# A change to a kernel

A Trainium2 kernel in Tile for eight cores. Each change is traced through the code before it is run; then its result is given, and at the end why.

## The inputs

From the reference program:

~~~python
kernel_name = 'mk_seq_postln_d1_jaxref_r8_995574'
_drawn_inputs = setup_float32
def setup_float32(seed: int=0):
    np.random.seed(seed)
    _w = jnp.asarray
    def _L0_attn_setup():
        import jax, jax.numpy as jnp
        import numpy as np
        B, S, DM = (2, 256, 256)
        H, KVH, HD = (16, 4, 128)
        REP = H // KVH
        ROPE_BASE = 10000.0
        EPS = 1e-06
        def _rope_tables(seq_len, dim):
            inv_freq = 1.0 / ROPE_BASE ** (jnp.arange(0, dim, 2, dtype=jnp.float32) / dim)
            t = jnp.arange(seq_len, dtype=jnp.float32)
            freqs = jnp.outer(t, inv_freq)
            emb = jnp.concatenate([freqs, freqs], -1)
            return (jnp.cos(emb), jnp.sin(emb))
        def _rotate_half(x):
            d = x.shape[-1] // 2
            return jnp.concatenate([-x[..., d:], x[..., :d]], axis=-1)
        key = jax.random.key(0)
        k0, k1, k2, k3, k4 = jax.random.split(key, 5)
        w = lambda k, o, i: jax.random.normal(k, (o, i), jnp.float32) * (1.0 / np.sqrt(i))
        return {'x': jax.random.normal(k0, (B, S, DM), jnp.float32), 'Wq': w(k1, H * HD, DM), 'Wk': w(k2, KVH * HD, DM), 'Wv': w(k3, KVH * HD, DM), 'Wo': w(k4, DM, H * HD)}
    _L0_attn_in = _L0_attn_setup()
    def _L0_ffn_setup():
        import jax, jax.numpy as jnp
        import numpy as np
        D_MODEL = 256
        HIDDEN = int(2 * D_MODEL * 4 / 3)
        def ternary_quant(w):
            s = jnp.mean(jnp.abs(w))
            q = jnp.clip(jnp.round(w / s), -1.0, 1.0) * s
            return w + jax.lax.stop_gradient(q - w)
        key = jax.random.key(0)
        k0, k1, k2, k3 = jax.random.split(key, 4)
        x = jax.random.normal(k0, (4, 512, D_MODEL), dtype=jnp.float32)
        std_in = 1.0 / np.sqrt(D_MODEL)
        std_h = 1.0 / np.sqrt(HIDDEN)
        w1 = jax.random.uniform(k1, (HIDDEN, D_MODEL), jnp.float32, -std_in, std_in)
        w3 = jax.random.uniform(k2, (HIDDEN, D_MODEL), jnp.float32, -std_in, std_in)
        w2 = jax.random.uniform(k3, (D_MODEL, HIDDEN), jnp.float32, -std_h, std_h)
        return {'x': x, 'w1': w1, 'w3': w3, 'w2': w2}
    _L0_ffn_in = _L0_ffn_setup()
    _d = {'L0_attn_x': _L0_attn_in['x'], 'L0_attn_Wq': _L0_attn_in['Wq'], 'L0_attn_Wk': _L0_attn_in['Wk'], 'L0_attn_Wv': _L0_attn_in['Wv'], 'L0_attn_Wo': _L0_attn_in['Wo'], 'L0_ffn_w1': _L0_ffn_in['w1'], 'L0_ffn_w3': _L0_ffn_in['w3'], 'L0_ffn_w2': _L0_ffn_in['w2']}
    _x0 = _d['L0_attn_x']
    _d['L0_attn_x'] = jax.random.normal(jax.random.fold_in(jax.random.key(0), 1), (1, 1024, 256), dtype=_x0.dtype)
    del _x0
    return _d
def setup_float32(seed=0):
    import zlib
    import numpy as np
    out = dict(_drawn_inputs(seed))
    spreads = {}
    factors = {}
    for name, (base, spread) in spreads.items():
        noise = np.random.default_rng([zlib.crc32(name.encode()), seed]).standard_normal(out[name].shape)
        drawn = base * np.exp(spread * noise) if base else spread * noise
        out[name] = jnp.asarray(drawn.astype(out[name].dtype))
    for name, factor in factors.items():
        out[name] = (out[name] * factor).astype(out[name].dtype)
    return out
def setup_inputs():
    return {k: jnp.asarray(v).astype(jnp.bfloat16) for k, v in setup_float32(0).items()}
~~~

## The kernel

This version passes the check below. Lines that stand in the diff are not repeated here, as marked.

~~~python
from contextlib import ExitStack
import ml_dtypes
import numpy as np
from concourse import bass, mybir
BF = mybir.dt.bfloat16
F32 = mybir.dt.float32
AF = mybir.ActivationFunctionType
ALU = mybir.AluOpType
AX = mybir.AxisListType
G = [list(range(8))]
# ... lines 11 to 16 stand in the diff
        "L0_attn_Wq": (HEADS, None),
        "L0_attn_Wk": (HEADS, None),
        "L0_attn_Wv": (HEADS, None),
        "L0_attn_Wo": (None, HEADS),
    }
def _tables():
    bf = ml_dtypes.bfloat16
    inv = 1.0 / 10000.0 ** (np.arange(0, 128, 2, dtype=np.float32) / 128.0)
    ang = np.arange(1024, dtype=np.float32)[None, :] * np.concatenate([inv, inv])[:, None].astype(np.float32)
    cs = np.stack([np.cos(ang), np.sin(ang)], 1)
    cs = cs.reshape(128, 2, 2, 512).transpose(2, 0, 1, 3)
    ident = np.eye(128, dtype=np.float32)
    rotT = np.zeros((128, 128), np.float32)
    for f in range(64):
        rotT[f + 64, f] = -1.0
        rotT[f, f + 64] = 1.0
    mask = np.triu(np.ones((128, 128), np.float32))
    consts = np.concatenate([ident, rotT, mask], 1)
    tab = np.zeros((128, 16), np.float32)
    tab[:, 0:8] = np.arange(8) % 2
    tab[:, 8:16] = 1.0
    tab[0:6, 15] = 0.0
    tab[WIN:, 8:16] = 0.0
    return np.ascontiguousarray(cs).astype(bf), consts.astype(bf), tab
def kernel(tc, ins, outs):
    nc = tc.nc
    x, Wq, Wk, Wv, Wo = (ins["L0_attn_" + n] for n in ("x", "Wq", "Wk", "Wv", "Wo"))
    w1, w3, w2 = (ins["L0_ffn_" + n] for n in ("w1", "w3", "w2"))
    out = outs[0]
    cs_np, consts_np, tab_np = _tables()
    cs_d = nc.inline_tensor(cs_np, "rope_cs")
    consts_d = nc.inline_tensor(consts_np, "mat_consts")
    tab_d = nc.inline_tensor(tab_np, "core_tab")
    with ExitStack() as st:
        pool = st.enter_context(tc.sbuf_pool(name="sbuf", bufs=1))
# ... lines 52 to 57 stand in the diff
        wqT = pool.tile([128, 2, 512], BF, name="wqT")
        woT = pool.tile([128, 4, 256], BF, name="woT")
        cs = pool.tile([128, 2, 512], BF, name="cs")
        con = pool.tile([128, 384], BF, name="con")
        tab = pool.tile([128, 16], F32, name="tab")
# ... lines 63 to 252 stand in the diff
            mv = wk.tile([128, 2], F32, name="mv")
            nc.vector.bn_aggr(out=mv[:], in_=st6[:])
            ve = wk.tile([128, 1], F32, name="ve")
            nc.vector.tensor_scalar(out=ve[:], in0=mv[:, 1:2], scalar1=1e-5, scalar2=None, op0=ALU.add)
            rs = wk.tile([128, 1], F32, name="rs")
            nc.gpsimd.tensor_tensor(out=rs[:], in0=ve[:], in1=mhalf[:], op=ALU.pow)
# ... lines 259 to 265 stand in the diff
            nc.tensor.matmul(zp[:], lhsT=ident, rhs=yall[:, bass.ds(pid_t % 2 + 2 * r, 1), :].rearrange("p o f -> p (o f)"), start=False, stop=r == 3)
        x1 = pool.tile([128, 256], F32, name="x1")
        x1b = pool.tile([128, 256], BF, name="x1b")
        layernorm(zp[:], x1b[:], x1[:])
        xtp = p1.tile([128, 2, 128], BF, name="ps_m")
        for k in range(2):
            nc.tensor.transpose(xtp[:, k, :], x1b[:, k * 128:(k + 1) * 128], ident)
        x1T = pool.tile([128, 2, 128], BF, name="x1T")
        nc.scalar.activation(out=x1T[:], in_=xtp[:], func=AF.Copy)
        gT = pool.tile([128, 6, 128], BF, name="gT")
        for b in range(2):
            h1 = pp.tile([128, 3, 128], F32, name="ps_blk")
            h3 = pp.tile([128, 3, 128], F32, name="ps_y")
            for i, hp in enumerate((h1, h3)):
                for j in range(3):
                    jj = b * 3 + j
                    for k in range(2):
                        nc.tensor.matmul(hp[:, j, :], lhsT=w13all[:, jj * 128:(jj + 1) * 128, i, k], rhs=x1T[:, k, :], start=k == 0, stop=k == 1)
            th = wk.tile([128, 3, 128], F32, name="th")
            nc.scalar.activation(out=th[:], in_=h1[:], func=AF.Tanh, scale=half[:, 0:1])
            sl_ = wk.tile([128, 3, 128], F32, name="sl_")
            nc.vector.scalar_tensor_tensor(out=sl_[:], in0=th[:], scalar=1.0, in1=h1[:], op0=ALU.add, op1=ALU.mult)
            nc.vector.tensor_tensor(out=gT[:, b * 3:b * 3 + 3, :], in0=sl_[:], in1=h3[:], op=ALU.mult)
        fp = p1.tile([128, 256], F32, name="ps_m")
        for j in range(6):
            nc.tensor.matmul(fp[:], lhsT=gT[:, j, :], rhs=w2all[:, :, j * 32:(j + 1) * 32], start=j == 0, stop=j == 5)
        z2 = pool.tile([128, 256], F32, name="z2")
        nc.vector.scalar_tensor_tensor(out=z2[:], in0=fp[:], scalar=fin[:], in1=x1[:], op0=ALU.mult, op1=ALU.add)
        xo = pool.tile([128, 256], BF, name="xo")
        layernorm(z2[:], xo[:])
        inc = cc.remote_dma_broadcast_einops(every[:], xo[:], remote_sem=sem_o, repeat="R p f -> S p R f")
        cc.wait_inc(sem_o, inc, acquire=[every[:]])
        ov = out[0].rearrange("(g h p) f -> p h g f", g=2, p=128)
        for g, eng in enumerate((nc.sync, nc.scalar)):
            eng.dma_start(out=ov[:, :, g, :], in_=every[:].rearrange("p (h g) f -> p h g f", g=2)[:, :, g, :])
~~~

## The check

Each version is built for the chip and then run in the instruction-level simulator with its race detector on. The run must end, and the outputs must be finite and agree with the reference within bounds. A version can fail by a data race, a semaphore race, a deadlock, NaN or inf, wrong values, a read of memory that it has not written, or a refusal by the build. The simulator fills memory that was never written with NaN and refuses most reads of bytes that still belong to an earlier tile. Tile gives a tile its slot at its first write; tiles of one tag take their slots in the order in which the code first writes them, while other ready work may be reordered; a deadlock over slots is found when the kernel is built.

## Change 1, to the kernel above

~~~diff
--- before.py
+++ after.py
@@ -11,6 +11,13 @@
 HEADS = ("core_a", "core_b")
 HID = 682
 WIN = 86
+ENG = {'Krawa': 'DVE', 'Krawb': 'DVE', 'WvE': 'ACT', 'mn1': 'DVE', 'yE1': 'DVE', 'ot2': 'DVE', 'oT2': 'DVE', 'mn3': 'DVE'}
+ORDER = """
+Kpb Kpa Krawb Kuwb Krawa Kyb Kuwa WqT Keb Wm WvT Kminb Kya WqA Kfb Wt Kea WqD WvE Ktb Kmina We P1 Kfa KtEb Vp Wab raw1
+Kta VE P0 uw1 P2 KtEa raw0 St raw2 uw0 Y1 Se Y0 e1 uw2 E1 P3 mn1 e0 f1 Sr raw3 mn0 run Y2 uw3 SC1 e2 S0 tps f0 S1 tot
+SC0 mk1 half Y3 mn2 mk0 AV1 e3 AV0 dr1 n0 mn3 ot1 n1 dr0 f3 t1 ot0 T1 f2 SC3 oT1 n2 T0 mk3 SC2 t2 oT0 WO1 mk2 t0 AV3 yE1
+Ew AV2 dr3 WO0 ot3 dr2 ot2 yE0 T3 oT3 T2 oT2 WO3 yE3 WO2 yE2
+"""
 def input_shard_spec():
     return {
         "L0_attn_x": (None, "hbm", None),
@@ -52,6 +59,7 @@
         wk = st.enter_context(tc.sbuf_pool(name="work", bufs=2))
         pp = st.enter_context(tc.psum_pool(name="ps", bufs=2))
         p1 = st.enter_context(tc.psum_pool(name="ps1", bufs=1))
+        st.enter_context(tc.manual_schedule())
         xT = pool.tile([128, 2, 512], BF, name="xT")
         wkT = pool.tile([128, 2, 128], BF, name="wkT")
         wvT = pool.tile([128, 2, 128], BF, name="wvT")
@@ -63,190 +71,302 @@
         xres = pool.tile([128, 256], BF, name="xres")
         w13n = pool.tile([96, 2, 256], BF, name="w13n")
         w2n = pool.tile([32, 8, 96], BF, name="w2n")
+        wvn = pool.tile([128, 256], BF, name="wvn")
+        wqn = pool.tile([128, 4, 256], BF, name="wqn")
+        zt = pool.tile([128, 512], BF, name="zt")
+        v = pool.tile([128, 4, 130], BF, name="v")
+        emine = pool.tile([128, 68], F32, name="emine")
+        ones = pool.tile([128, 128], F32, name="ones")
+        mhalf = pool.tile([128, 1], F32, name="mhalf")
+        ysend = pool.tile([128, 8, 256], BF, name="ysend")
+        act0 = pool.tile([128, 1], BF, name="act0")
         nc.sync.dma_start_transpose(out=xT[:], in_=x[0])
-        nc.scalar.dma_start_transpose(out=wkT[:], in_=Wk[:, :])
-        pid_g = nc.gpsimd.partition_id()
-        nc.gpsimd.dma_start(out=cs[:], in_=cs_d[bass.ds(pid_g % 2, 1)].rearrange("o p a t -> p (o a) t"))
+        nc.sync.dma_start_transpose(out=wkT[:], in_=Wk[:, :])
+        nc.sync.dma_start_transpose(out=woT[:], in_=Wo[:, :])
         nc.scalar.dma_start(out=con[:], in_=consts_d[:, :])
-        nc.sync.dma_start_transpose(out=wqT[:], in_=Wq[:, :])
-        nc.scalar.dma_start_transpose(out=wvT[:], in_=Wv[:, :])
-        nc.sync.dma_start_transpose(out=woT[:], in_=Wo[:, :])
-        zt = pool.tile([128, 512], BF, name="zt")
+        nc.scalar.dma_start(out=wqn[:], in_=Wq.rearrange("(h p) d -> p h d", p=128))
+        nc.scalar.dma_start(out=tab[:], in_=tab_d[:, :])
+        nc.scalar.dma_start(out=wvn[:], in_=Wv[:, :])
         nc.vector.memset(zt[:], 0.0)
         nc.vector.memset(w13n[64:96, :, :], 0.0)
         nc.vector.memset(w2n[:], 0.0)
-        v = pool.tile([128, 4, 130], BF, name="v")
         nc.vector.memset(v[:, :, 128:130], 1.0)
-        emine = pool.tile([128, 68], F32, name="emine")
         nc.vector.memset(emine[:], 0.0)
+        pid_g = nc.gpsimd.partition_id()
+        nc.gpsimd.dma_start(out=cs[:], in_=cs_d[bass.ds(pid_g % 2, 1)].rearrange("o p a t -> p (o a) t"))
+        last = HID - WIN
+        w_start = nc.s_assert_within(pid_g * WIN - (pid_g // 7) * (7 * WIN - last), 0, last,
+                                     skip_runtime_bounds_check_because="86 pid - 6 [pid = 7] lies in 0..596")
+        nc.gpsimd.dma_start(out=w13n[0:WIN, 0, :], in_=w1[bass.ds(w_start, WIN), :])
+        nc.gpsimd.dma_start(out=w13n[0:WIN, 1, :], in_=w3[bass.ds(w_start, WIN), :])
+        w2r = w2[bass.ds(pid_g * 32, 32), :]
+        nc.gpsimd.dma_start(out=w2n[:, 0:7, 0:WIN], in_=w2r[:, 0:7 * WIN].rearrange("p (r i) -> p r i", r=7))
+        nc.gpsimd.dma_start(out=w2n[:, 7, 6:WIN], in_=w2r[:, 7 * WIN:HID])
+        nc.gpsimd.memset(mhalf[:], -0.5)
+        nc.gpsimd.memset(ones[:], 1.0)
+        nc.gpsimd.memset(ysend[:], 0.0)
+        nc.scalar.activation(out=act0[:], in_=zt[:, 0:1], func=AF.Exp)
+        pid_t = nc.tensor.partition_id()
         pid_v = nc.vector.partition_id()
+        pid_a = nc.scalar.partition_id()
         pid_s = nc.sync.partition_id()
-        nc.sync.dma_start(out=tab[:], in_=tab_d[:, :])
-        last = HID - WIN
-        w_start = nc.s_assert_within(pid_s * WIN - (pid_s // 7) * (7 * WIN - last), 0, last, skip_runtime_bounds_check_because="86 pid - 6 [pid = 7] lies in 0..596")
-        nc.sync.dma_start(out=w13n[0:WIN, 0, :], in_=w1[bass.ds(w_start, WIN), :])
-        nc.sync.dma_start(out=w13n[0:WIN, 1, :], in_=w3[bass.ds(w_start, WIN), :])
-        w2r = w2[bass.ds(pid_s * 32, 32), :]
-        nc.sync.dma_start(out=w2n[:, 0:7, 0:WIN], in_=w2r[:, 0:7 * WIN].rearrange("p (r i) -> p r i", r=7))
-        nc.sync.dma_start(out=w2n[:, 7, 6:WIN], in_=w2r[:, 7 * WIN:HID])
         nc.sync.dma_start(out=xres[:], in_=x[0, bass.ds((pid_s // 2) * 128, 128), :])
         ident, rotT, mask = con[:, 0:128], con[:, 128:256], con[:, 256:384]
-        ones = pool.tile([128, 128], F32, name="ones")
-        nc.gpsimd.memset(ones[:], 1.0)
-        mhalf = pool.tile([128, 1], F32, name="mhalf")
-        nc.gpsimd.memset(mhalf[:], -0.5)
-        ysend = pool.tile([128, 8, 256], BF, name="ysend")
-        nc.gpsimd.memset(ysend[:], 0.0)
-        kf = pool.tile([128, 512], BF, name="kf")
-        qf = pool.tile([128, 4, 4, 128], BF, name="qf")
-        def warm(n, lhsT, rhs):
-            for _ in range(n):
-                d = pp.tile([128, 512], F32, name="ps_blk")
-                nc.tensor.matmul(d[:], lhsT=lhsT, rhs=rhs, start=True, stop=True)
-        warm(7, zt[:, 0:128], zt[:])
-        def rope_elu(ps, cs_ap, shp, dst, min_engine):
-            raw = wk.tile([128, 512], BF, name="raw")
-            nc.scalar.activation(out=raw[:], in_=ps, func=AF.Copy)
-            uw = wk.tile([128, 2, 512], BF, name="uw")
-            if shp is None:
-                o, r = uw[:], raw[:].unsqueeze(1).to_broadcast([128, 2, 512])
-            else:
-                o = uw[:].rearrange("p a (h t) -> p a h t", h=4)
-                r = raw[:].rearrange("p (h t) -> p h t", h=4).unsqueeze(1).to_broadcast([128, 2, 4, 128])
-            nc.vector.tensor_tensor(out=o, in0=r, in1=cs_ap, op=ALU.mult)
-            yps = pp.tile([128, 512], F32, name="ps_y")
-            nc.tensor.matmul(yps[:], lhsT=ident, rhs=uw[:, 0, :], start=True, stop=False)
-            nc.tensor.matmul(yps[:], lhsT=rotT, rhs=uw[:, 1, :], start=False, stop=True)
-            e = wk.tile([128, 512], BF, name="e")
-            nc.scalar.activation(out=e[:], in_=yps[:], func=AF.Exp)
-            if min_engine is nc.vector:
-                nc.vector.tensor_scalar(out=e[:], in0=e[:], scalar1=1.0, scalar2=None, op0=ALU.min)
-            else:
-                min_engine.tensor_scalar(out=e[:], in0=e[:], scalar1=1.0, scalar2=0.0, op0=ALU.min, op1=ALU.max)
-            nc.vector.scalar_tensor_tensor(out=dst, in0=yps[:], scalar=1.0, in1=e[:], op0=ALU.add, op1=ALU.max)
-        kps = pp.tile([128, 512], F32, name="ps_blk")
-        for k in range(2):
-            nc.tensor.matmul(kps[:], lhsT=wkT[:, k, :], rhs=xT[:, k, :], start=k == 0, stop=k == 1)
-        rope_elu(kps[:], cs[:], None, kf[:], nc.vector)
-        vps = p1.tile([128, 4, 128], F32, name="ps_m")
-        for c in range(4):
-            for k in range(2):
-                nc.tensor.matmul(vps[:, c, :], lhsT=xT[:, k, c * 128:(c + 1) * 128], rhs=wvT[:, k, :], start=k == 0, stop=k == 1)
-        nc.scalar.activation(out=v[:, :, 0:128], in_=vps[:], func=AF.Copy)
-        def q_stage(c):
-            sl = slice(c * 128, (c + 1) * 128)
-            ps = pp.tile([128, 4, 128], F32, name="ps_blk")
-            for h in range(4):
-                for k in range(2):
-                    nc.tensor.matmul(ps[:, h, :], lhsT=wqT[:, k, h * 128:(h + 1) * 128], rhs=xT[:, k, sl], start=k == 0, stop=k == 1)
-            rope_elu(ps[:].rearrange("p h t -> p (h t)"), cs[:, :, sl].unsqueeze(2).to_broadcast([128, 2, 4, 128]), 4,
-                     qf[:, c, :, :].rearrange("p h t -> p (h t)"), nc.gpsimd)
-        wT = pool.tile([128, 576], BF, name="wT")
-        nc.vector.tensor_scalar(out=w13n[:], in0=w13n[:], scalar1=tab[0:96, bass.ds(pid_v + 8, 1)], scalar2=None, op0=ALU.mult)
-        wps = p1.tile([128, 576], BF, name="ps_w")
-        for i in range(2):
-            for k in range(2):
-                o = (i * 2 + k) * 96
-                nc.tensor.transpose(wps[:, o:o + 96], w13n[:, i, k * 128:(k + 1) * 128], ident[0:96, 0:96])
-        for j in range(6):
-            nc.tensor.transpose(wps[:, 384 + j * 32:416 + j * 32], w2n[:].rearrange("p r i -> p (r i)")[:, j * 128:(j + 1) * 128], ident[0:32, 0:32])
-        nc.scalar.activation(out=wT[:], in_=wps[:], func=AF.Copy)
-        nc.vector.tensor_reduce(out=emine[:, 65:68], in_=wT[:].rearrange("p (a b) -> p a b", a=3), op=ALU.add,
-                                axis=AX.X, apply_absolute_value=True)
-        ktp = p1.tile([128, 4, 128], BF, name="ps_m")
-        for c in range(4):
-            nc.tensor.transpose(ktp[:, c, :], kf[:, c * 128:(c + 1) * 128], ident)
-        kt = pool.tile([128, 4, 128], BF, name="kt")
-        nc.vector.tensor_copy(out=kt[:], in_=ktp[:])
-        stp = p1.tile([128, 2, 512], F32, name="ps_av")
-        regions = [stp[:, 0, 0:129], stp[:, 1, 0:129], stp[:, 1, 129:258], stp[:, 1, 258:387]]
-        for i, n in enumerate((4, 1, 2, 3)):
-            for c in range(n):
-                nc.tensor.matmul(regions[i], lhsT=kt[:, c, :], rhs=v[:, c, 0:129], start=c == 0, stop=c == n - 1)
-        nc.vector.tensor_copy(out=emine[:, 0:65].bitcast(BF)[:, 0:129], in_=regions[0])
-        run = pool.tile([128, 3, 129], F32, name="run")
-        nc.scalar.activation(out=run[:], in_=stp[:, 1, 0:387].rearrange("p (a b) -> p a b", a=3), func=AF.Copy)
         eall = pool.tile([128, 8, 68], F32, name="eall")
         w13all = pool.tile([128, 768, 2, 2], BF, name="w13all")
         w2all = pool.tile([128, 8, 192], BF, name="w2all")
         yall = pool.tile([128, 8, 256], BF, name="yall")
         every = pool.tile([128, 8, 256], BF, name="every")
-        cc = st.enter_context(tc.collective(replica_groups=G, shared_outs=[eall[:], w13all[:], w2all[:], yall[:], every[:]], sems=5))
-        sem_e, sem_w, sem_w2, sem_y, sem_o = cc.sems
-        inc = cc.remote_dma_broadcast_einops(eall[:], emine[:], remote_sem=sem_e, repeat="R p f -> S p R f")
-        cc.wait_inc(sem_e, inc, acquire=[eall[:]])
-        q_stage(0)
-        q_stage(1)
+        kf = pool.tile([128, 512], BF, name="kf")
+        kt = pool.tile([128, 4, 128], BF, name="kt")
+        qf = pool.tile([128, 4, 4, 128], BF, name="qf")
+        wT = pool.tile([128, 576], BF, name="wT")
+        run = pool.tile([128, 3, 129], F32, name="run")
         S = pool.tile([128, 4, 130], BF, name="S")
-        nc.vector.tensor_scalar(
-            out=S[:, 0, 0:129], in0=eall[:, bass.ds((pid_v // 2) * 2, 1), 0:65].rearrange("p o f -> p (o f)").bitcast(BF)[:, 0:129],
-            scalar1=tab[:, bass.ds(pid_v, 1)], scalar2=None, op0=ALU.mult)
-        nc.vector.tensor_tensor(out=S[:, 1:4, 0:129], in0=run[:], in1=S[:, 0:1, 0:129].to_broadcast([128, 3, 129]), op=ALU.add)
-        tps = p1.tile([128, 8, 3], F32, name="ps_w")
-        nc.tensor.matmul(tps[:], lhsT=ones[:], rhs=eall[:, :, 65:68], start=True, stop=True)
         tot = pool.tile([128, 3], F32, name="tot")
-        nc.vector.tensor_reduce(out=tot[:], in_=tps[:].rearrange("p r a -> p a r"), op=ALU.add, axis=AX.X)
         half = pool.tile([128, 3], F32, name="half")
         nhalf = pool.tile([128, 3], F32, name="nhalf")
-        nc.gpsimd.tensor_scalar(out=half[:], in0=tot[:], scalar1=0.5 / (HID * 256), scalar2=None, op0=ALU.mult)
-        nc.gpsimd.tensor_scalar(out=nhalf[:], in0=tot[:], scalar1=-0.5 / (HID * 256), scalar2=None, op0=ALU.mult)
         fin = pool.tile([128, 1], F32, name="fin")
-        nc.gpsimd.tensor_tensor(out=fin[:], in0=half[:, 0:1], in1=half[:, 1:2], op=ALU.mult)
-        nc.gpsimd.tensor_tensor(out=fin[:], in0=fin[:], in1=half[:, 2:3], op=ALU.mult)
-        nc.gpsimd.tensor_scalar(out=fin[:], in0=fin[:], scalar1=4.0, scalar2=None, op0=ALU.mult)
         neg = pool.tile([128, 576], BF, name="neg")
         qw13 = pool.tile([128, 96, 2, 2], BF, name="qw13")
         qw2 = pool.tile([128, 192], BF, name="qw2")
+        den_ps = p1.tile([128, 4, 4], F32, name="ps_den")
+        def warm(n, lhsT, rhs):
+            for _ in range(n):
+                d = pp.tile([128, 512], F32, name="ps_blk")
+                nc.tensor.matmul(d[:], lhsT=lhsT, rhs=rhs, start=True, stop=True)
+        warm(6, zt[:, 0:128], zt[:])
+        def evac(on, out, in_):
+            if on == "ACT":
+                nc.scalar.activation(out=out, in_=in_, func=AF.Copy)
+            else:
+                nc.vector.tensor_copy(out=out, in_=in_)
+        T, ops = {}, {}
+        def op(f):
+            ops[f.__name__.rstrip('_')] = f
+            return f
+        def rope_ops(sfx, src, dst, cs_ap, n, names, heads):
+            n_raw, n_uw, n_y, n_e, n_min, n_f = names
+            def raw():
+                T["raw" + sfx] = r = wk.tile([128, n], BF, name=f"raw{n}")
+                evac(ENG.get(n_raw, "ACT"), r[:], src())
+            def uw():
+                T["uw" + sfx] = t = wk.tile([128, 2, n], BF, name=f"uw{n}")
+                r = T["raw" + sfx][:]
+                o, i = t[:], r.unsqueeze(1).to_broadcast([128, 2, n])
+                if heads:
+                    o = t[:].rearrange("p a (h t) -> p a h t", h=4)
+                    i = r.rearrange("p (h t) -> p h t", h=4).unsqueeze(1).to_broadcast([128, 2, 4, 128])
+                nc.vector.tensor_tensor(out=o, in0=i, in1=cs_ap, op=ALU.mult)
+            def y():
+                T["y" + sfx] = t = pp.tile([128, 512], F32, name="ps_y")
+                nc.tensor.matmul(t[:, 0:n], lhsT=ident, rhs=T["uw" + sfx][:, 0, :], start=True, stop=False)
+                nc.tensor.matmul(t[:, 0:n], lhsT=rotT, rhs=T["uw" + sfx][:, 1, :], start=False, stop=True)
+            def e():
+                T["e" + sfx] = t = wk.tile([128, n], BF, name=f"e{n}")
+                nc.scalar.activation(out=t[:], in_=T["y" + sfx][:, 0:n], func=AF.Exp)
+            def mn():
+                t = T["e" + sfx]
+                if ENG.get(n_min, "DVE" if n < 512 else "POOL") == "DVE":
+                    nc.vector.tensor_scalar(out=t[:], in0=t[:], scalar1=1.0, scalar2=None, op0=ALU.min)
+                else:
+                    nc.gpsimd.tensor_scalar(out=t[:], in0=t[:], scalar1=1.0, scalar2=None, op0=ALU.min)
+            def f():
+                nc.vector.scalar_tensor_tensor(out=dst, in0=T["y" + sfx][:, 0:n], scalar=1.0, in1=T["e" + sfx][:], op0=ALU.add, op1=ALU.max)
+            for name, fn in zip(names, (raw, uw, y, e, mn, f)):
+                ops[name] = fn
+        for i, sfx in enumerate("ab"):
+            sl = slice(i * 256, (i + 1) * 256)
+            def kp(sfx=sfx, sl=sl):
+                T["kps" + sfx] = t = pp.tile([128, 512], F32, name="ps_blk")
+                for k in range(2):
+                    nc.tensor.matmul(t[:, 0:256], lhsT=wkT[:, k, :], rhs=xT[:, k, sl], start=k == 0, stop=k == 1)
+            def ktr(sfx=sfx, i=i):
+                T["ktp" + sfx] = t = pp.tile([128, 4, 128], BF, name="ps_m")
+                for c in range(2):
+                    o = (2 * i + c) * 128
+                    nc.tensor.transpose(t[:, c, :], kf[:, o:o + 128], ident)
+            def kte(sfx=sfx, i=i):
+                evac(ENG.get("KtE" + sfx, "DVE"), kt[:, 2 * i:2 * i + 2, :], T["ktp" + sfx][:, 0:2, :])
+            ops["Kp" + sfx], ops["Kt" + sfx], ops["KtE" + sfx] = kp, ktr, kte
+            rope_ops("k" + sfx, lambda sfx=sfx: T["kps" + sfx][:, 0:256], kf[:, sl], cs[:, :, sl], 256,
+                     [n + sfx for n in ("Kraw", "Kuw", "Ky", "Ke", "Kmin", "Kf")], False)
+        @op
+        def WqT():
+            T["wqp"] = t = pp.tile([128, 2, 512], BF, name="ps_blk")
+            for k in range(2):
+                for h in range(4):
+                    nc.tensor.transpose(t[:, k, h * 128:(h + 1) * 128], wqn[:, h, k * 128:(k + 1) * 128], ident)
+        @op
+        def WqA():
+            evac("ACT", wqT[:, 0, :], T["wqp"][:, 0, :])
+        @op
+        def WqD():
+            evac("DVE", wqT[:, 1, :], T["wqp"][:, 1, :])
+        @op
+        def WvT():
+            T["wvp"] = t = pp.tile([128, 4, 128], BF, name="ps_m")
+            for k in range(2):
+                nc.tensor.transpose(t[:, k, :], wvn[:, k * 128:(k + 1) * 128], ident)
+        @op
+        def WvE():
+            evac(ENG.get("WvE", "DVE"), wvT[:], T["wvp"][:, 0:2, :])
+        @op
+        def Vp():
+            T["vps"] = t = pp.tile([128, 4, 128], F32, name="ps_blk")
+            for c in range(4):
+                for k in range(2):
+                    nc.tensor.matmul(t[:, c, :], lhsT=xT[:, k, c * 128:(c + 1) * 128], rhs=wvT[:, k, :], start=k == 0, stop=k == 1)
+        @op
+        def VE():
+            evac("ACT", v[:, :, 0:128], T["vps"][:])
+        @op
+        def Wm():
+            nc.vector.tensor_scalar(out=w13n[:], in0=w13n[:], scalar1=tab[0:96, bass.ds(pid_v + 8, 1)], scalar2=None, op0=ALU.mult)
+        @op
+        def Wt():
+            T["wps"] = t = pp.tile([128, 1024], BF, name="ps_blk")
+            for i in range(2):
+                for k in range(2):
+                    o = (i * 2 + k) * 96
+                    nc.tensor.transpose(t[:, o:o + 96], w13n[:, i, k * 128:(k + 1) * 128], ident[0:96, 0:96])
+            for j in range(6):
+                nc.tensor.transpose(t[:, 384 + j * 32:416 + j * 32], w2n[:].rearrange("p r i -> p (r i)")[:, j * 128:(j + 1) * 128], ident[0:32, 0:32])
+        @op
+        def We():
+            evac("ACT", wT[:], T["wps"][:, 0:576])
+        @op
+        def Wab():
+            nc.vector.tensor_reduce(out=emine[:, 65:68], in_=wT[:].rearrange("p (a b) -> p a b", a=3), op=ALU.add,
+                                    axis=AX.X, apply_absolute_value=True)
+        @op
+        def St():
+            T["stt"] = t = pp.tile([128, 512], F32, name="ps_av")
+            for c in range(4):
+                nc.tensor.matmul(t[:, 0:129], lhsT=kt[:, c, :], rhs=v[:, c, 0:129], start=c == 0, stop=c == 3)
+        @op
+        def Se():
+            nc.vector.tensor_copy(out=emine[:, 0:65].bitcast(BF)[:, 0:129], in_=T["stt"][:, 0:129])
+        @op
+        def Sr():
+            T["str"] = t = pp.tile([128, 512], F32, name="ps_av")
+            for n in (1, 2, 3):
+                for c in range(n):
+                    nc.tensor.matmul(t[:, (n - 1) * 129:n * 129], lhsT=kt[:, c, :], rhs=v[:, c, 0:129], start=c == 0, stop=c == n - 1)
+        @op
+        def run_():
+            evac("ACT", run[:], T["str"][:, 0:387].rearrange("p (a b) -> p a b", a=3))
+        cc = st.enter_context(tc.collective(replica_groups=G, shared_outs=[eall[:], w13all[:], w2all[:], yall[:], every[:]], sems=5))
+        sem_e, sem_w, sem_w2, sem_y, sem_o = cc.sems
+        @op
+        def E1():
+            inc = cc.remote_dma_broadcast_einops(eall[:], emine[:], remote_sem=sem_e, repeat="R p f -> S p R f")
+            cc.wait_inc(sem_e, inc, acquire=[eall[:]])
+        @op
+        def S0():
+            nc.vector.tensor_scalar(
+                out=S[:, 0, 0:129], in0=eall[:, bass.ds((pid_v // 2) * 2, 1), 0:65].rearrange("p o f -> p (o f)").bitcast(BF)[:, 0:129],
+                scalar1=tab[:, bass.ds(pid_v, 1)], scalar2=None, op0=ALU.mult)
+        @op
+        def S1():
+            e = nc.gpsimd if ENG.get("S1", "POOL") == "POOL" else nc.vector
+            e.tensor_tensor(out=S[:, 1:4, 0:129], in0=run[:], in1=S[:, 0:1, 0:129].to_broadcast([128, 3, 129]), op=ALU.add)
+        @op
+        def tps():
+            T["tps"] = t = p1.tile([128, 256], F32, name="ps_w")
+            nc.tensor.matmul(t[:, 0:24], lhsT=ones[:], rhs=eall[:, :, 65:68], start=True, stop=True)
+        @op
+        def tot_():
+            nc.vector.tensor_reduce(out=tot[:], in_=T["tps"][:, 0:24].rearrange("p (r a) -> p a r", a=3), op=ALU.add, axis=AX.X)
+        @op
+        def half_():
+            nc.gpsimd.tensor_scalar(out=half[:], in0=tot[:], scalar1=0.5 / (HID * 256), scalar2=None, op0=ALU.mult)
+            nc.gpsimd.tensor_scalar(out=nhalf[:], in0=tot[:], scalar1=-0.5 / (HID * 256), scalar2=None, op0=ALU.mult)
         for i in range(3):
             sl = slice(i * 192, (i + 1) * 192)
-            nc.vector.tensor_scalar(out=neg[:, sl], in0=wT[:, sl], scalar1=nhalf[:, i:i + 1], scalar2=None, op0=ALU.is_lt)
-            o, a, b = qw2[:], wT[:, sl], neg[:, sl]
-            if i < 2:
-                o = qw13[:, :, i, :].rearrange("p n k -> p k n")
-                a, b = (t.rearrange("p (k n) -> p k n", k=2) for t in (a, b))
-            nc.vector.scalar_tensor_tensor(out=o, in0=a, scalar=half[:, i:i + 1], in1=b, op0=ALU.is_gt, op1=ALU.subtract)
-        def o_stage(c):
+            def less(i=i, sl=sl):
+                nc.gpsimd.tensor_scalar(out=neg[:, sl], in0=wT[:, sl], scalar1=nhalf[:, i:i + 1], scalar2=None, op0=ALU.is_lt)
+            def tern(i=i, sl=sl):
+                o, a, b = qw2[:], wT[:, sl], neg[:, sl]
+                if i < 2:
+                    o = qw13[:, :, i, :].rearrange("p n k -> p k n")
+                    a, b = (t.rearrange("p (k n) -> p k n", k=2) for t in (a, b))
+                nc.gpsimd.scalar_tensor_tensor(out=o, in0=a, scalar=half[:, i:i + 1], in1=b, op0=ALU.is_gt, op1=ALU.subtract)
+            ops[f"n{i}"], ops[f"t{i}"] = less, tern
+        @op
+        def Ew():
+            w13r = w13all[:].rearrange("p (r n) i k -> p r (n i k)", r=8)
+            inc = cc.remote_dma_broadcast_einops(w13r, qw13[:].rearrange("p n i k -> p (n i k)"), remote_sem=sem_w, repeat="R p f -> S p R f")
+            cc.wait_inc(sem_w, inc, acquire=[w13r])
+            inc = cc.remote_dma_broadcast_einops(w2all[:], qw2[:], remote_sem=sem_w2, repeat="R p f -> S p R f")
+            cc.wait_inc(sem_w2, inc, acquire=[w2all[:]])
+            nc.gpsimd.tensor_tensor(out=fin[:], in0=half[:, 0:1], in1=half[:, 1:2], op=ALU.mult)
+            nc.gpsimd.tensor_tensor(out=fin[:], in0=fin[:], in1=half[:, 2:3], op=ALU.mult)
+            nc.gpsimd.tensor_scalar(out=fin[:], in0=fin[:], scalar1=4.0, scalar2=None, op0=ALU.mult)
+        def chunk_ops(c):
             sl = slice(c * 128, (c + 1) * 128)
-            sp = pp.tile([128, 4, 128], F32, name="ps_blk")
-            nc.tensor.matmul(sp[:], lhsT=kf[:, sl], rhs=qf[:, c, :, :], start=True, stop=True)
-            A = wk.tile([128, 4, 128], BF, name="A")
-            nc.vector.tensor_tensor(out=A[:], in0=sp[:], in1=mask.unsqueeze(1).to_broadcast([128, 4, 128]), op=ALU.mult)
-            av = p1.tile([128, 2, 512], F32, name="ps_av")
-            for h in range(4):
-                o = av[:, h // 2, (h % 2) * 129:(h % 2) * 129 + 129]
-                nc.tensor.matmul(o, lhsT=qf[:, c, h, :], rhs=S[:, c, 0:129], start=True, stop=False)
-                nc.tensor.matmul(o, lhsT=A[:, h, :], rhs=v[:, c, 0:129], start=False, stop=True)
-            av4 = av[:, :, 0:258].rearrange("p b (h f) -> p b h f", f=129)
-            den = wk.tile([128, 2, 2, 1], F32, name="den")
-            nc.vector.tensor_scalar(out=den[:], in0=av4[:, :, :, 128:129], scalar1=1e-6, scalar2=None, op0=ALU.add)
-            rec = wk.tile([128, 2, 2, 1], F32, name="rec")
-            nc.vector.reciprocal(out=rec[:], in_=den[:])
-            o_tok = wk.tile([128, 2, 2, 128], BF, name="o_tok")
-            nc.vector.tensor_tensor(out=o_tok[:], in0=av4[:, :, :, 0:128], in1=rec[:].to_broadcast([128, 2, 2, 128]), op=ALU.mult)
-            otp = p1.tile([128, 4, 128], BF, name="ps_m")
-            for h in range(4):
-                nc.tensor.transpose(otp[:, h, :], o_tok[:, h // 2, h % 2, :], ident)
-            oT = wk.tile([128, 4, 128], BF, name="oT")
-            nc.scalar.activation(out=oT[:], in_=otp[:], func=AF.Copy)
-            yp = pp.tile([128, 256], F32, name="ps_y")
-            for h in range(4):
-                nc.tensor.matmul(yp[:], lhsT=oT[:, h, :], rhs=woT[:, h, :], start=h == 0, stop=h == 3)
-            nc.vector.tensor_copy(out=ysend[:, bass.ds(pid_v % 2 + 2 * c, 1), :].rearrange("p o f -> p (o f)"), in_=yp[:])
-            return oT
-        o_stage(0)
-        w13r = w13all[:].rearrange("p (r n) i k -> p r (n i k)", r=8)
-        inc = cc.remote_dma_broadcast_einops(w13r, qw13[:].rearrange("p n i k -> p (n i k)"), remote_sem=sem_w, repeat="R p f -> S p R f")
-        cc.wait_inc(sem_w, inc, acquire=[w13r])
-        inc = cc.remote_dma_broadcast_einops(w2all[:], qw2[:], remote_sem=sem_w2, repeat="R p f -> S p R f")
-        cc.wait_inc(sem_w2, inc, acquire=[w2all[:]])
-        q_stage(2)
-        o_stage(1)
-        q_stage(3)
-        o_stage(2)
-        oT = o_stage(3)
+            def P():
+                T["P", c] = t = pp.tile([128, 4, 128], F32, name="ps_blk")
+                for h in range(4):
+                    for k in range(2):
+                        nc.tensor.matmul(t[:, h, :], lhsT=wqT[:, k, h * 128:(h + 1) * 128], rhs=xT[:, k, sl], start=k == 0, stop=k == 1)
+            rope_ops(f"q{c}", lambda: T["P", c][:].rearrange("p h t -> p (h t)"), qf[:, c, :, :].rearrange("p h t -> p (h t)"),
+                     cs[:, :, sl].unsqueeze(2).to_broadcast([128, 2, 4, 128]), 512,
+                     [f"{n}{c}" for n in ("raw", "uw", "Y", "e", "mn", "f")], True)
+            def SC():
+                T["SC", c] = t = pp.tile([128, 4, 128], F32, name="ps_blk")
+                nc.tensor.matmul(t[:], lhsT=kf[:, sl], rhs=qf[:, c, :, :], start=True, stop=True)
+            def mk():
+                T["A", c] = t = wk.tile([128, 4, 128], BF, name="A")
+                nc.vector.tensor_tensor(out=t[:], in0=T["SC", c][:], in1=mask.unsqueeze(1).to_broadcast([128, 4, 128]), op=ALU.mult)
+            def AV():
+                T["av", c] = t = pp.tile([128, 4, 128], F32, name="ps_av")
+                A = T["A", c]
+                for h in range(4):
+                    nc.tensor.matmul(t[:, h, :], lhsT=qf[:, c, h, :], rhs=S[:, c, 0:128], start=True, stop=False)
+                    nc.tensor.matmul(t[:, h, :], lhsT=A[:, h, :], rhs=v[:, c, 0:128], start=False, stop=True)
+                for h in range(4):
+                    nc.tensor.matmul(den_ps[:, c, h:h + 1], lhsT=qf[:, c, h, :], rhs=S[:, c, 128:129], start=True, stop=False)
+                    nc.tensor.matmul(den_ps[:, c, h:h + 1], lhsT=A[:, h, :], rhs=v[:, c, 128:129], start=False, stop=True)
+            def dr():
+                den = wk.tile([128, 4], F32, name="den")
+                nc.vector.tensor_scalar(out=den[:], in0=den_ps[:, c, :], scalar1=1e-6, scalar2=None, op0=ALU.add)
+                T["rec", c] = t = wk.tile([128, 4], F32, name="rec")
+                nc.vector.reciprocal(out=t[:], in_=den[:])
+            def ot():
+                T["ot", c] = t = wk.tile([128, 4, 128], BF, name="o_tok")
+                if ENG.get(f"ot{c}", "ACT") == "DVE":
+                    nc.vector.tensor_tensor(out=t[:], in0=T["av", c][:], in1=T["rec", c][:].unsqueeze(2).to_broadcast([128, 4, 128]), op=ALU.mult)
+                else:
+                    for h in range(4):
+                        nc.scalar.activation(out=t[:, h, :], in_=T["av", c][:, h, :], func=AF.Copy, scale=T["rec", c][:, h:h + 1])
+            def TT():
+                T["otp", c] = t = pp.tile([128, 4, 128], BF, name="ps_m")
+                for h in range(4):
+                    nc.tensor.transpose(t[:, h, :], T["ot", c][:, h, :], ident)
+            def oT():
+                T["oT", c] = t = wk.tile([128, 4, 128], BF, name="oT")
+                evac(ENG.get(f"oT{c}", "ACT"), t[:], T["otp", c][:])
+            def WO():
+                T["yp", c] = t = p1.tile([128, 256], F32, name="ps_w")
+                for h in range(4):
+                    nc.tensor.matmul(t[:], lhsT=T["oT", c][:, h, :], rhs=woT[:, h, :], start=h == 0, stop=h == 3)
+            def yE():
+                on = ENG.get(f"yE{c}", "ACT")
+                pid = pid_a if on == "ACT" else pid_v
+                evac(on, ysend[:, bass.ds(pid % 2 + 2 * c, 1), :].rearrange("p o f -> p (o f)"), T["yp", c][:])
+            for f, n in ((P, "P"), (SC, "SC"), (mk, "mk"), (AV, "AV"), (dr, "dr"), (ot, "ot"), (TT, "T"), (oT, "oT"), (WO, "WO"), (yE, "yE")):
+                ops[f"{n}{c}"] = f
+        for c in range(4):
+            chunk_ops(c)
+        order = ORDER.split()
+        assert sorted(order) == sorted(ops), set(ops) ^ set(order)
+        for name in order:
+            ops[name]()
+        oT = T["oT", int(order[-1][-1])]
         inc = cc.remote_dma_broadcast_einops(yall[:], ysend[:], remote_sem=sem_y, rearrange="R p S f -> S p R f")
         cc.wait_inc(sem_y, inc, acquire=[yall[:]])
-        warm(11, ident, oT[:].rearrange("p h t -> p (h t)"))
+        warm(6, ident, oT[:].rearrange("p h t -> p (h t)"))
         def layernorm(src, dst, dst2=None):
             st6 = wk.tile([128, 6], F32, name="st6")
             nc.vector.bn_stats(out=st6[:], in_=src)
@@ -259,7 +379,6 @@
             for d in (dst, dst2):
                 if d is not None:
                     nc.vector.tensor_scalar(out=d, in0=src, scalar1=mv[:, 0:1], scalar2=rs[:], op0=ALU.subtract, op1=ALU.mult)
-        pid_t = nc.tensor.partition_id()
         zp = pp.tile([128, 256], F32, name="ps_y")
         nc.tensor.matmul(zp[:], lhsT=ident, rhs=xres[:], start=True, stop=False)
         for r in range(4):
~~~

### Trace

1. The diff, hunk by hunk.
 - Constants: adds `ENG` (engine choices) and `ORDER` (a list of op names).
 - Contexts: adds `tc.manual_schedule()` beside the unchanged `pp` (name "ps", bufs=2) and `p1` (name "ps1", bufs=1).
 - Loads: `wqT` and `wvT` are no longer filled by transposing DMAs. `wqn` and `wvn` are loaded plainly and transposed on the PE. All DMA transposes go to sync. The w1, w3, w2 and `cs` loads go to gpsimd, and `tab` and `con` to scalar.
 - Body: K is split in halves a and b. The ops become closures keyed in `ops` and run in `ORDER`. `ps_m` and `ps_av` tiles move from `p1` to `pp`. `ps_w` stays in `p1`, and `ps_den` is new in `p1`. Ternary work moves to gpsimd. `E1` and `Ew` hold the exchanges of `eall`, `w13all` and `w2all`.
 - Tail: `warm(6, ...)` replaces `warm(11, ...)`, and the `pid_t` read moves up.

2. Loads. Each new name has a writer: `wqn` by `rearrange("(h p) d -> p h d")`, 512 rows as [128,4,256]; `wvn` as [128,256]. `WqT` writes `t[:, k, h*128:...]` from `wqn[:, h, k*128:...]`. For k=0, h=0 that is the transpose of rows 0..127, columns 0..127, which is the layout `wqT[d, k, row]` needs; k=1, h=3 ends at 512. `WqA` copies half 0 and `WqD` half 1. The bf16 transposes write a bf16 tile with unit step and even runs, so every pair is an aligned word. The memsets of `w13n[64:96]` and `w2n` precede the gpsimd DMAs on the same tiles, and Tile orders overlapping accesses. For core 7, `w_start` is 602-6=596, and 596+86=682 is within bounds.

3. Do two transposing streams overlap? `xT`, `wkT` and `woT` are all issued from `nc.sync`, which is one stream. The Trainium skill's DMA page describes corruption between different streams, so this closes.

4. Do the ops read only what has been written, in `ORDER`? `Kpb Kpa Krawb Kuwb Krawa Kyb Kuwa`: each half follows raw, uw, y, e, min, f. `Kfb` precedes `Ktb`, and `Kfa` precedes `Kta`. `WvT`, `WvE`, `Vp`, `VE` come in that order. `We` precedes `Wab`; `KtEa`, `KtEb` and `VE` precede `St`; `Se` and `Wab` precede `E1`. `S0` and `S1` come after `E1` and before `AV1`. `tps tot half` precede `n0`, and `t0` precedes `Ew`. No hole is found.

5. Could the manual order deadlock on slots? The `ps_blk` sequence is Kpb, Kpa, WqT, Wt, P1, Vp, P0, P2, P3, SC1, SC0, SC3, SC2. `Wt` takes Kpa's slot after `Krawa`; `P1` takes WqT's after `WqA` and `WqD`; `Vp` takes Wt's after `We`. P0 follows `raw1`, P2 follows `VE`, P3 follows `raw0`, SC1 follows `raw2`, and SC0 follows `raw3`. SC3 follows `mk1` and SC2 follows `mk0`. The `ps_y` sequence Kyb, Kya, Y1, Y0, Y2, Y3 has `f1` before Y2 and `f0` before Y3. For `ps_av`, St, Sr, AV1, AV0, AV3, AV2: `Se` precedes AV1, `run` precedes AV0, `ot1` precedes AV3, and `ot0` precedes AV2. For `ps_m`, WvT, Ktb, Kta, T1, T0, T3, T2: `WvE` precedes Kta, `KtEb` precedes T1, `KtEa` precedes T0, `oT1` precedes T3, and `oT0` precedes T2. For `ps_w`: `tot`, WO1, `yE1`, WO0, `yE0`, WO3, `yE3`, WO2. The order is free of cycles by tag.

6. The work tags rotate over two slots. `raw2` follows `uw1` and `raw3` follows `uw0`; `uw2` follows Y1 and `uw3` follows Y0. `e2` follows f1 and `e3` follows f0. `mk3` follows AV1, and `ot3` follows T1. No cycle here either.

7. Accumulation flags. In `AV`, each `t[:, h, :]` does start=True and then start=False on the same columns before the next head starts, so a bank clear only hits finished groups. The same holds for `den_ps[:, c, h:h+1]`: the pair completes before the next first matmul. Finished data survive because only bits are cleared, as the Trainium skill's PSUM page states. In `Sr`, the groups n=1, 2, 3 are sequential too. These values stand.

8. Engine legality. The gpsimd ops `half`, `n*`, `t*`, `mn*` and `S1` have operands `tot`, `half`, `nhalf`, `wT`, `neg`, `qw13`, `qw2`, `run`, `S` and `e`, all in SBUF. The `tps` result in PSUM is read by `nc.vector.tensor_reduce`. Dropping `ALU.max` with 0.0 on the gpsimd min changes nothing, since exp is not negative.

9. PSUM room. Does the set of tags fit 8 banks of 2 KiB? First, calibrate the count on the passing code. `pp` has `ps_blk` (2 slots x 1 bank) and `ps_y` (2 x 1), which is 4. `p1` has `ps_m` (1), `ps_w` with [128,576] BF = 1152 B (1), and `ps_av` with [128,2,512] F32 = 4096 B (2), which is 4. The total is 8, exactly full. The `name=` argument acts as the tag there: `h1` and `sp` share "ps_blk", and counting by variable instead would have burst the same 8.

10. Now the new version. The `pp` tags, each with bufs=2, are:
 - `ps_blk`: the largest tile is 2048 B ([128,512] F32, [128,1024] BF), 1 bank x 2 = 2.
 - `ps_y`: [128,512] F32, 2.
 - `ps_av`: [128,512] F32, 2.
 - `ps_m`: [128,4,128] BF = 1024 B, padded to a bank, 2.
 That is 8 already. The `p1` tags with bufs=1 are:
 - `ps_den`: [128,4,4] F32 = 64 B, padded to 1.
 - `ps_w`: [128,256] F32 = 1024 B, 1.
 - `ps_m`, still there from the unchanged `xtp = p1.tile([128, 2, 128], BF, name="ps_m")` and `fp = p1.tile(...)`: 1.
 The sum is 11 banks, 22 KiB against 16 KiB per partition.

11. Could anything reduce 11 to 8? Both pools are entered on `st` and stay open to the end, so neither returns its banks. No `tile()` call passes its own slot count. Even if the two `ps_m` tags were merged, more than 8 remain. `manual_schedule()` is not defined in the printed lines; its name speaks of ordering, and nothing printed shows it resizing pools.

12. SBUF growth. `wqn` adds 2 KiB, `wvn` 0.5 KiB, and the split raw/uw/e tags a few KiB, against about 208 KiB usable. The totals stay small.

13. Weighing. Data order, slot order, flags and operand placement hold. The PSUM demand of 11 banks against 8 is met at build time, before any instruction runs, and on every schedule. The forecast is a refusal by the build for lack of PSUM space. The remaining doubt is whether the allocator shares banks between tags whose tiles do not live together, though the passing kernel's exact fit of 8 suggests per-tag slots.

Verdict before the run: the build refuses it (chance of passing: 9 in 100).

### Result

The version was refused by the build.

~~~text
ValueError: I-428: Engine Pool is invalid for TensorScalarPtr instruction. Must be DVE. A scalar_tensor_tensor runs only on the Vector engine (DVE), and the compiler refuses the program. Use nc.vector.scalar_tensor_tensor
~~~

## Trying a fix

The message refuses a TensorScalarPtr instruction on engine Pool and says that a scalar_tensor_tensor runs only on DVE. The change has one such call: in `tern`, `nc.gpsimd.scalar_tensor_tensor(out=o, in0=a, scalar=half[:, i:i + 1], in1=b, op0=ALU.is_gt, op1=ALU.subtract)`, which the loop registers as `t0`, `t1` and `t2`. The version before issued the same arithmetic from `nc.vector`; the move of the ternary work to gpsimd set the refusal off. The operands are all in SBUF, so placement is not the matter. The repair has to issue this two-input form from `nc.vector`. The other calls of that form, in `f`, in the gate and in `z2`, are already there. The `less` comparison is a gpsimd `tensor_scalar`, a form the passing kernel also issues on Pool, and keeps its new engine.

~~~diff
--- before.py
+++ after.py
@@ -292,5 +292,5 @@
                     o = qw13[:, :, i, :].rearrange("p n k -> p k n")
                     a, b = (t.rearrange("p (k n) -> p k n", k=2) for t in (a, b))
-                nc.gpsimd.scalar_tensor_tensor(out=o, in0=a, scalar=half[:, i:i + 1], in1=b, op0=ALU.is_gt, op1=ALU.subtract)
+                nc.vector.scalar_tensor_tensor(out=o, in0=a, scalar=half[:, i:i + 1], in1=b, op0=ALU.is_gt, op1=ALU.subtract)
             ops[f"n{i}"], ops[f"t{i}"] = less, tern
         @op
~~~

The only Pool call of the refused form is gone. Each `t` still follows its `n` in `ORDER`, so the new wait of DVE on Pool points backwards and closes no cycle. Two risks remain. The comparisons in `less` take a pointer scalar on Pool, which the passing kernel never did. The count of step 10, 11 PSUM banks against 8, also stands unless the refusal came after the allocation. Together they leave about an even chance. Chance of passing: 50 in 100.

The patched version was refused by the build.

~~~text
ValueError: Not enough space for pool "ps1" with 6 kb per partition, max_allocated=0 in MemoryType.PSUM. There was 0 banks left
Pool allocated at kernel.py:61
~~~

### A second try, on top of the first

The run shows that the refusal over Pool is gone and that a fault it hid now shows, the one that steps 9 to 11 count. In `pp` the change puts `ps_blk`, `ps_y`, `ps_av` and `ps_m` at two banks each: all 8, hence 0 left. `ps1` asks 6 kb for `ps_den`, `ps_w` and `ps_m`. A repair has to give back three banks. Moving WvT's, Kta's, Ktb's and TT's tiles to `p1` gives back two: in `ORDER` WvE, KtEb, KtEa, oT1, oT0 and oT3 each precede the next `ps_m` writer. Dropping `ps_w` gives the third: `tps` to `tot` fits in `ps_m` between KtEa and T1, and WO fits in `ps_y` after `f3` and `f2`. `ps_av` cannot be halved, since AV0 precedes `ot1`, `ot1` needs the `rec` of `dr1`, and `dr1` reads the bank of `den_ps` that AV0 writes before it.

~~~diff
--- before.py
+++ after.py
@@ -183,5 +183,5 @@
                     nc.tensor.matmul(t[:, 0:256], lhsT=wkT[:, k, :], rhs=xT[:, k, sl], start=k == 0, stop=k == 1)
             def ktr(sfx=sfx, i=i):
-                T["ktp" + sfx] = t = pp.tile([128, 4, 128], BF, name="ps_m")
+                T["ktp" + sfx] = t = p1.tile([128, 4, 128], BF, name="ps_m")
                 for c in range(2):
                     o = (2 * i + c) * 128
@@ -206,5 +206,5 @@
         @op
         def WvT():
-            T["wvp"] = t = pp.tile([128, 4, 128], BF, name="ps_m")
+            T["wvp"] = t = p1.tile([128, 4, 128], BF, name="ps_m")
             for k in range(2):
                 nc.tensor.transpose(t[:, k, :], wvn[:, k * 128:(k + 1) * 128], ident)
@@ -274,5 +274,5 @@
         @op
         def tps():
-            T["tps"] = t = p1.tile([128, 256], F32, name="ps_w")
+            T["tps"] = t = p1.tile([128, 256], F32, name="ps_m")
             nc.tensor.matmul(t[:, 0:24], lhsT=ones[:], rhs=eall[:, :, 65:68], start=True, stop=True)
         @op
@@ -342,5 +342,5 @@
                         nc.scalar.activation(out=t[:, h, :], in_=T["av", c][:, h, :], func=AF.Copy, scale=T["rec", c][:, h:h + 1])
             def TT():
-                T["otp", c] = t = pp.tile([128, 4, 128], BF, name="ps_m")
+                T["otp", c] = t = p1.tile([128, 4, 128], BF, name="ps_m")
                 for h in range(4):
                     nc.tensor.transpose(t[:, h, :], T["ot", c][:, h, :], ident)
@@ -349,5 +349,5 @@
                 evac(ENG.get(f"oT{c}", "ACT"), t[:], T["otp", c][:])
             def WO():
-                T["yp", c] = t = p1.tile([128, 256], F32, name="ps_w")
+                T["yp", c] = t = pp.tile([128, 256], F32, name="ps_y")
                 for h in range(4):
                     nc.tensor.matmul(t[:], lhsT=T["oT", c][:, h, :], rhs=woT[:, h, :], start=h == 0, stop=h == 3)
~~~

Now `pp` takes 6 banks for `ps_blk`, `ps_y` and `ps_av`, and `p1` takes 2 for `ps_den` and `ps_m`: 8 in all. Every reader that frees a slot stands in `ORDER` before the writer that takes it: `yE1` precedes WO3 and `yE0` precedes WO2. So no slot cycle is expected. What remains is whatever this refusal hid: the pointer-scalar comparisons on Pool, the manual schedule around the exchanges, or a race no check has reached. Chance of passing: 66 in 100.

The patched version passed the check.

The run confirms that with these moves the build finds room and the check passes, `less` still on Pool; nothing was run on a chip. The engine line was run alone, the five PSUM hunks only together. The patch cures both faults. It gives up the ternary step on Pool, the second `ps_m` slot, so that T0 now waits for `oT1`, and the bank of `ps_w`, whose tiles now wait on `ps_m` and `ps_y`.

## Why change 1 failed

Two rules refuse this version. The first comes from the first message: Pool does not accept the form `scalar_tensor_tensor`, which runs only on DVE. Before the change the printed calls of that form stood on `nc.vector`, which protected them.

The second was hidden behind it. PSUM has eight banks per partition, as the Trainium skill's PSUM page states, and each pool whose `tile()` calls pass neither their own slot count nor `offset=` holds, for as long as it is open, its number of buffers times the bank-padded size of every tag in it. Without `offset=`, tags whose tiles never live together are still added up, and the same name in two open pools counts twice. Before the change the two pools filled the space exactly, so every bank added had to be paid for by another. Moving `ps_av` added none, since its largest tile shrank from two banks to one as its slots went from one to two. The three extra banks are the two of `ps_m` in `pp`, while `p1` kept its own `ps_m`, and the one of `ps_den`.

On a chip. The build refuses this version, so no program exists and nothing reaches a chip.

The trace in hindsight. The trace foresaw a refusal but missed the one that the build reported first. Step 8 should have decided the first run. Under "Engine legality" it lists `t*` among the gpsimd ops and tests only that the operands lie in SBUF; the instruction itself is invalid on Pool. Its `mn*` is also too wide: `ENG` puts `mn1` and `mn3` on DVE, and only `mn0` and `mn2` run on Pool, which has no part in either refusal. Step 13's "operand placement hold" is true but not enough, and its forecast of "a refusal by the build for lack of PSUM space" names a fault that is real but was not the one reported first.

The count in step 10 was borne out once the engine was mended: the next build refused `ps1` for want of banks. Step 11 also held: `manual_schedule()` did not resize the pools. Step 13's doubt, whether tags that do not live together share banks, is answered: they do not. The patched version comes to 8 banks and passes.

To carry over. When a change moves an operation from `nc.vector` to `nc.gpsimd`, check that Pool accepts that very instruction, as well as where its operands lie: here `tensor_scalar` was accepted on Pool and `scalar_tensor_tensor` was refused. A fault found by counting, such as 11 PSUM banks against 8, does not end the search: another refusal may be reported before it.
